# A change to a kernel

A Trainium2 kernel in raw Bass. Each change is traced through the code before it is run; then its result is given, and at the end why.

## The inputs

From the reference program:

~~~python
kernel_name = 'mk_prb_d1_jaxref_r8_d59b60'
_drawn_inputs = setup_inputs
def setup_inputs(seed: int=0):
    np.random.seed(seed)
    _w = jnp.asarray
    def _L0_attn_setup():
        import jax, jax.numpy as jnp
        import numpy as np
        N_HEADS = 16
        ROPE_BASE = 10000.0
        def _rope_tables(seq_len, d_head, dtype):
            inv_freq = 1.0 / ROPE_BASE ** (jnp.arange(0, d_head, 2, dtype=jnp.float32) / d_head)
            t = jnp.arange(seq_len, dtype=jnp.float32)
            freqs = t[:, None] * inv_freq[None, :]
            return (jnp.cos(freqs).astype(dtype), jnp.sin(freqs).astype(dtype))
        def _apply_rope(x, cos, sin):
            half = x.shape[-1] // 2
            x1, x2 = (x[..., :half], x[..., half:])
            return jnp.concatenate([x1 * cos - x2 * sin, x2 * cos + x1 * sin], axis=-1)
        key = jax.random.key(seed)
        k1, k2, k3 = jax.random.split(key, 3)
        d_model = 128
        x = jax.random.normal(k1, (2, 256, d_model), dtype=jnp.float32)
        w_qkv = jax.random.normal(k2, (d_model, 3 * d_model), dtype=jnp.float32) * d_model ** (-0.5)
        w_out = jax.random.normal(k3, (d_model, d_model), dtype=jnp.float32) * d_model ** (-0.5)
        return {'x': x, 'w_qkv': w_qkv, 'w_out': w_out}
    _L0_attn_in = _L0_attn_setup()
    def _L0_ffn_setup():
        import jax, jax.numpy as jnp
        import numpy as np
        D_MODEL = 128
        D_FF = 512
        NUM_EXPERTS = 8
        B, N = (16, 128)
        key = jax.random.key(seed)
        ks = jax.random.split(key, 7)
        s_in = 1.0 / np.sqrt(D_MODEL)
        s_ff = 1.0 / np.sqrt(D_FF)
        return {'x': jax.random.normal(ks[0], (B, N, D_MODEL), dtype=jnp.float32), 'Wr': jax.random.uniform(ks[1], (D_MODEL, NUM_EXPERTS), jnp.float32, -s_in, s_in), 'br': jax.random.uniform(ks[2], (NUM_EXPERTS,), jnp.float32, -s_in, s_in), 'W1': jax.random.uniform(ks[3], (NUM_EXPERTS, D_MODEL, D_FF), jnp.float32, -s_in, s_in), 'b1': jax.random.uniform(ks[4], (NUM_EXPERTS, D_FF), jnp.float32, -s_in, s_in), 'W2': jax.random.uniform(ks[5], (NUM_EXPERTS, D_FF, D_MODEL), jnp.float32, -s_ff, s_ff), 'b2': jax.random.uniform(ks[6], (NUM_EXPERTS, D_MODEL), jnp.float32, -s_ff, s_ff)}
    _L0_ffn_in = _L0_ffn_setup()
    _d = {'L0_attn_x': _L0_attn_in['x'], 'L0_attn_w_qkv': _L0_attn_in['w_qkv'], 'L0_attn_w_out': _L0_attn_in['w_out'], 'L0_ffn_Wr': _L0_ffn_in['Wr'], 'L0_ffn_br': _L0_ffn_in['br'], 'L0_ffn_W1': _L0_ffn_in['W1'], 'L0_ffn_b1': _L0_ffn_in['b1'], 'L0_ffn_W2': _L0_ffn_in['W2'], 'L0_ffn_b2': _L0_ffn_in['b2']}
    _x0 = _d['L0_attn_x']
    _d['L0_attn_x'] = jax.random.normal(jax.random.fold_in(jax.random.key(seed), 1), (16, 512, 128), dtype=_x0.dtype)
    del _x0
    return _d
def setup_inputs(seed=0):
    import zlib
    import numpy as np
    out = dict(_drawn_inputs(seed))
    spreads = {}
    factors = {'L0_ffn_b1': 3.023}
    for name, (base, spread) in spreads.items():
        noise = np.random.default_rng([zlib.crc32(name.encode()), seed]).standard_normal(out[name].shape)
        drawn = base * np.exp(spread * noise) if base else spread * noise
        out[name] = jnp.asarray(drawn.astype(out[name].dtype))
    for name, factor in factors.items():
        out[name] = (out[name] * factor).astype(out[name].dtype)
    return out
~~~

## The kernel

This version passes the check below. Parts that the changes do not touch are left out, as marked.

~~~python
import concourse.bass as bass
from concourse import mybir
from contextlib import ExitStack
def layernorm_attention_moe_kernel(
    nc: bass.Bass,
    x: bass.AP,
    w_qkv: bass.AP,
    w_out: bass.AP,
    Wr: bass.AP,
    br: bass.AP,
    W1: bass.AP,
    b1: bass.AP,
# ... lines 13 to 24 left out
):
# ... lines 26 to 32 left out
    B, S, D = x.shape
    E, _, F = W1.shape
    H = 16
    DH = D // H
    SCALE = float(DH) ** -0.5
    EPS = 1e-5
    TT = S // 128
    FC = F // 128
    KB = 64
    NBLK = S // KB
    PH = 4
    SLOTS = 18
    BANK = 512
    HALF_COLS = 4 * S
    RUNS = [(0, 0, 3), (1, 24, 2), (2, 40, 1)]
    M_ROW = 6 * DH
    ROWS = M_ROW + 3
    ROW_GROUP = 64
    def pieces(chunk):
# ... lines 52 to 54 left out
        return [(chunk % 2, j, 0)] + ([(chunk % 2, 8 - j, S - KB * j)] if j else [])
    PLACE = {(pp, j): (c, col) for c in range(9) for pp, j, col in pieces(c)}
    GAPS = 12
    def cluster(c):
        k = 3 * (c // 2)
# ... lines 60 to 66 stand in the diff
    def masked_after(half, group):
        return half * N_MASK // 2 + 2 * sum(GROUP_OPS[:group + 1])
# ... lines 69 to 78 left out
    def at(n_per_row, b, off, j):
        if isinstance(b, tuple):
            return b[0] * (2 * n_per_row) + ((b[1] + off) * n_per_row + j + 1)
        return min((b + off) * n_per_row + j + 1, B * n_per_row)
    def later(value):
        return not isinstance(value, int) or value > 0
# ... lines 85 to 92 left out
    with ctx:
        def sb(name, shape, dt):
            return ctx.enter_context(nc.sbuf_tensor(name, shape, dt))
        def sem(name):
            return ctx.enter_context(nc.semaphore(name))
        q_stack = [sb(f"q_stack{i}", [128, 2 * HALF_COLS], bf16) for i in range(2)]
# ... lines 99 to 101 left out
        x_in = sb("x_in", [128, TT, D], fp32)
        x_res = sb("x_res", [128, TT, D], fp32)
        out_sb = sb("out_sb", [128, TT, D], fp32)
        xnT = [sb(f"xnT{i}", [128, S], fp32) for i in range(2)]
        x_sum = sb("x_sum", [128, 1], fp32)
        stats = sb("stats", [128, TT, 6], fp32)
        mean_var = sb("mean_var", [128, TT, 2], fp32)
        var_eps = sb("var_eps", [128, TT], fp32)
        rstd = sb("rstd", [128, TT], fp32)
        minus_half = sb("minus_half", [128, TT], fp32)
        rope_a = sb("rope_a", [128, 2, S], fp32)
        rope_b = sb("rope_b", [128, 2, S], fp32)
# ... lines 114 to 120 stand in the diff
        denom = sb("denom", [128, S], fp32)
        recip = sb("recip", [128, 4 * 16], fp32)
        hT = sb("hT", [128, FC, S], fp32)
        ffn = [sb(f"ffn{i}", [128, TT, D], fp32) for i in range(2)]
        resid = sb("resid", [128, TT, D], fp32)
        w1_sb = sb("w1_sb", [128, F], fp32)
        w1_hi = sb("w1_hi", [128, F], fp32r)
# ... lines 128 to 134 left out
        xnT_hi = [sb(f"xnT_hi{i}", [128, S], fp32r) for i in range(2)]
# ... lines 136 to 142 left out
        ident = sb("ident", [128, 128], fp32)
# ... lines 144 to 146 left out
        ring_ps = [ctx.enter_context(nc.psum_tensor(f"ring_ps{i}", [128, 2 * BANK], fp32)) for i in range(3)]
        pv_ps = ctx.enter_context(nc.psum_tensor("pv_ps", [128, BANK], fp32))
        misc_ps = ctx.enter_context(nc.psum_tensor("misc_ps", [128, BANK], fp32))
# ... lines 150 to 153 left out
        w_ready = sem("w_ready")
# ... lines 155 to 158 left out
        stats_done = sem("stats_done")
        aggr_done = sem("aggr_done")
# ... lines 161 to 164 left out
        xnT_done = sem("xnT_done")
        hi_done = sem("hi_done")
        lo_done = sem("lo_done")
        w1_hi_done = sem("w1_hi_done")
# ... lines 169 to 173 left out
        expert_loaded = sem("expert_loaded")
        proj_done = sem("proj_done")
        rope_done = sem("rope_done")
# ... lines 177 to 181 left out
        parts_written = [[sem(f"{qk}_written{h}") for h in range(2)] for qk in "qk"]
        stack_loaded = [sem(f"stack_loaded{h}") for h in range(2)]
        max_mm_done = sem("max_mm_done")
        block_max_done = sem("block_max_done")
# ... lines 186 to 191 stand in the diff
        masked = sem("masked")
        v_ps_done = sem("v_ps_done")
        v_done = sem("v_done")
        pv_done = sem("pv_done")
        pv_copied = sem("pv_copied")
        pv_written = sem("pv_written")
        gathered = sem("gathered")
        recip_done = sem("recip_done")
        recip_written = sem("recip_written")
        recip_spread = sem("recip_spread")
        attn_done = sem("attn_done")
        proj_out_done = sem("proj_out_done")
        residual_done = sem("residual_done")
        out_done = sem("out_done")
        ffn1_done = sem("ffn1_done")
        relu_done = sem("relu_done")
        ffn2_done = sem("ffn2_done")
        ffn_done = sem("ffn_done")
        stored = sem("stored")
        def proj_bank(b, i):
            return ring_ps[i // 2][:, BANK * (i % 2):BANK * (i % 2) + BANK] if b == -3 else misc_ps[:, :]
        def scores_buf(k):
# ... lines 214 to 219 stand in the diff
                step(b, b % 2, lambda off, b=b: 0 <= b + off < B)
        @block.sync
        def _(sp):
            sp.dma_start(x_in[:, :, :], x_v[0, :, :, :]).then_inc(x_loaded, 16)
            sp.dma_start(ident[:, :], ident_dram).then_inc(ident_loaded, 16)
# ... lines 225 to 235 left out
            for i in range(2):
                for g in range(2):
                    sp.dma_start(k_stack[i][ROW_GROUP * g + M_ROW:ROW_GROUP * g + ROWS, :],
                                 ones_dram[:, 0:2 * HALF_COLS]).then_inc(stack_const, 16)
            def write_parts(b, qk):
                split = value(sp, at(2, b, 2, qk))
                for half in range(2):
                    if qk == 0 and later(v := at(LOADS, b, 1, LOADS - 1)):
                        sp.wait_ge(stack_loaded[half], v)
                    if half == 0:
# ... lines 246 to 257 stand in the diff
                        to = slice(ROW_GROUP * g + row, ROW_GROUP * g + row + n * DH)
                        if qk == 0:
                            sp.dma_start(q_stack[par][to, cols],
                                         src[:, q_part:q_part + 1, :].to_broadcast([DH, n, HALF_COLS]))\
# ... lines 262 to 280 stand in the diff
                sp.wait_ge(const_loaded, CONSTS)
                if later(first):
                    sp.wait_ge(ffn_done, first)
# ... lines 284 to 288 left out
                sp.dma_start(w2_sb[1 - par][:, :, :], W2[e, :, :].rearrange("(c p) d -> p c d", p=128))\
                  .then_inc(expert_loaded, 16)
                with nc.allow_non_contiguous_dma(reason="a bias value per partition"):
                    sp.dma_start(b1_sb[1 - par][:, :], b1[e, :].rearrange("(c p) -> p c", p=128))\
                      .then_inc(expert_loaded, 16)
                    sp.dma_start(b2_sb[1 - par][:, :], b2[e, :].unsqueeze(0).to_broadcast([128, D]))\
                      .then_inc(expert_loaded, 16)
            def step(b, par, has):
# ... lines 297 to 321 stand in the diff
                if has(3):
                    load_experts(b, par)
            rows(sp, step)
            sp.wait_ge(stored, 16 * B)
        @block.gpsimd
        def _(pool):
            pool.memset(minus_half[:, :], -0.5).then_inc(half_ready, 1)
            pool.wait_ge(half_ready, 1)
            def fill_pads():
                pads = [(0, 8, 8, 1.0), (0, 16, 16, 0.0), (64, 0, 16, 0.0), (64, 24, 8, 1.0)]
                pool.wait_ge(rstd_done, 1)
                for n in range(8):
                    first, col, width, fill = pads[n % 4]
# ... lines 335 to 338 left out
            def diagonals(group, r):
                heads = slice(64 * r, 64 * r + 64)
# ... lines 341 to 362 left out
            def residual(b, par):
                pool.wait_ge(ffn_done, at(1, b, -1, 0))
                pool.wait_ge(res_loaded, at(16, b, -1, 15))
                if later(v := at(1, b, -2, 0)):
                    pool.wait_ge(out_done, v)
                pool.tensor_tensor(resid[:, :, :], ffn[1 - par][:, :, :], x_res[:, :, :], ALU.add)\
                    .then_inc(residual_done, 1)
# ... lines 370 to 375 stand in the diff
            def rest_of_xnT(b, par):
                pool.wait_ge(hi_done, at(1, b, 3, 0))
                pool.tensor_tensor(xnT_lo[1 - par][:, :], xnT[1 - par][:, :], xnT_hi[1 - par][:, :],
                                   ALU.subtract).then_inc(lo_done, 1)
            def normalise(b):
                pool.wait_ge(recip_spread, at(16, b, -1, 15))
                pool.tensor_tensor(numer[:, :], numer[:, :], denom[:, :], ALU.mult).then_inc(attn_done, 1)
            def rotate(b, qk):
                pool.wait_ge(rope_done, at(4, b, 2, 2 * qk + 1))
                pool.tensor_tensor(rope_a[:, qk, :], rope_a[:, qk, :], rope_b[:, qk, :], ALU.add)\
                    .then_inc(rotated, 1)
            def rest(b, qk):
                pool.wait_ge(part0_done, at(2, b, 2, qk))
                pool.tensor_tensor(rope_b[:, qk, :], rope_a[:, qk, :], parts[:, qk, 0, :], ALU.subtract)\
                    .then_inc(rest_done, 1)
            def last_part(b, qk):
                pool.wait_ge(part1_done, at(2, b, 2, qk))
                pool.tensor_tensor(parts[:, qk, 2, :], rope_b[:, qk, :], parts[:, qk, 1, :], ALU.subtract)\
# ... lines 394 to 423 stand in the diff
        @block.scalar
        def _(act):
# ... lines 426 to 428 left out
            def exp(b, k):
                act.wait_ge(scores_done, at(SLOTS, b, 0, k))
                last = k % 9 // 2
# ... lines 432 to 435 left out
            def copy_pv(b, off, half):
                act.wait_ge(pv_done, at(N_PV, b, off, 5 * half + 4))
                if half == 0 and later(v := at(32, b, off - 1, 31)):
                    act.wait_ge(pv_written, v)
                nc.scalar.activation(pv_sb[:, half, :], pv_ps[:, :], ACT.Copy).then_inc(pv_copied, 1)
            def write_pv(b, off, half):
                act.wait_ge(pv_copied, at(2, b, off, half))
# ... lines 443 to 459 stand in the diff
                  .then_inc(relu_done, 1)
            def copy_v(b, par):
# ... lines 462 to 464 left out
                for r in range(2):
                    nc.scalar.activation(
                        v_pad[1 - par][64 * r:64 * r + 64, :, :, 16 * r:16 * r + 8],
                        misc_ps[64 * r:64 * r + 64, :].rearrange("k (j p d) -> k j p d", j=NBLK, d=DH),
                        ACT.Copy).then_inc(v_done, 1)
            def copy_xnT(b, par):
                if later(v := at(1, b, 2, 0)):
                    act.wait_ge(route_ps_done, v)
# ... lines 473 to 478 stand in the diff
                if i == 0 and later(v := at(16, b, 1, 15)):
                    for half in range(2):
                        act.wait_ge(parts_written[qk][half], v)
                nc.scalar.activation(parts[:, qk, i, :], src[:, qk, :], ACT.Copy)\
# ... lines 483 to 500 stand in the diff
                        if has(2):
                            part(b, 0, 0)
                        if has(1):
                            relu(b, 1, 1 - par, 3)
# ... lines 505 to 530 stand in the diff
        @block.tensor
        def _(pe):
            pe.wait_ge(ident_loaded, 16)
            def slot_cols(half, r, pp):
                return half * HALF_COLS + (2 * r + pp) * S
            def scores(b, par, k, has):
# ... lines 537 to 546 left out
                for pp, j, col in pieces(chunk):
                    for g in range(2):
                        heads = slice(ROW_GROUP * g, ROW_GROUP * g + ROWS)
# ... lines 550 to 556 left out
            def max_scores(b, par, k, has):
# ... lines 558 to 578 left out
                for i, (pp, j, col) in enumerate(here):
                    width = S - KB * j
                    for g in range(2):
                        heads = slice(ROW_GROUP * g, ROW_GROUP * g + M_ROW)
                        for r in range(2):
                            c = slot_cols(half, r, pp)
                            last = nc.tensor.matmul(
                                max_buf(k)[64 * r:64 * r + 64, BANK * g + col:BANK * g + col + width],
                                q_stack[1 - par][heads, c + width - KB:c + width],
                                k_stack[1 - par][heads, c:c + width],
                                start=False, stop=i == n - 1, skip_group_check=True)
                last.then_inc(max_mm_done, 1)
            def pv(b, off, par, half, i):
                if i == 0:
                    pe.wait_ge(v_done, at(2, b, off, 1))
# ... lines 594 to 602 stand in the diff
                pe.wait_ge(masked, at(N_MASK, b, off, masked_after(half, i) - 1))
                for j in PV_PARTS[i]:
                    for p in range(PH):
                        ch, col = PLACE[p % 2, j]
                        col += BANK * (p // 2)
                        last = nc.tensor.matmul(pv_ps[32 * p:32 * p + 32, KB * j:S],
                                                v_pad[par][:, j, PH * half + p, :],
                                                probs[:, ch, col:col + S - KB * j],
                                                start=(j == 0), stop=(j == 4), skip_group_check=True)
                last.then_inc(pv_done, 1)
            def transpose_max(b, off, half):
                pe.wait_ge(row_max_done, at(16, b, off, 8 * half + 7))
                if later(v := at(2, b, off - 1, half)):
                    pe.wait_ge(pv_copied, v)
                for r in range(2):
                    last = nc.tensor.matmul(pv_ps[32 * r:32 * r + 32, 0:KB],
                                            row_max[:, half, :, :].rearrange("q p i -> q (p i)"),
                                            ident[:, KB * r:KB * r + KB], start=True, stop=True)
                last.then_inc(maxT_done, 1)
# ... lines 622 to 625 left out
            def project(b, off, par, i):
                if i == 0 or b == -3:
                    pe.wait_ge(lo_done, at(1, b, off, 0))
                split_product(proj_bank(b, i), w_rope_hi[:, i, :], w_rope_lo[:, i, :], par).then_inc(proj_done, 1)
# ... lines 630 to 634 left out
            def ffn2(b, par):
                pe.wait_ge(relu_done, at(FC, b, 1, FC - 1))
                for t in range(TT):
                    for c in range(FC):
                        last = nc.tensor.matmul(misc_ps[:, 128 * t:128 * t + 128],
                                                hT[:, c, 128 * t:128 * t + 128], w2_sb[1 - par][:, c, :],
                                                start=(c == 0), stop=(c == FC - 1))
                last.then_inc(ffn2_done, 1)
# ... lines 643 to 670 left out
            def misc(b, par, c, has):
# ... lines 672 to 691 left out
                if c == 4 and has(2) and b != -2:
                    pe.wait_ge(relu_done, at(FC, b, 1, 3))
                    project(b, 2, par, 3)
                if c == 5 and has(1):
                    if has(2):
                        pe.wait_ge(rope_done, at(4, b, 2, 3))
# ... lines 698 to 745 stand in the diff
                    for what, k in cluster(c):
                        if what == "s" and has(0):
# ... lines 748 to 750 left out
                    if c in PV_GAP and has(PV_GAP[c][0]):
                        off, half, i = PV_GAP[c]
                        pv(b, off, par if off == 0 else 1 - par, half, i)
                    misc(b, par, c, has)
            rows(pe, step)
        @block.vector
        def _(dve):
            def order_weights():
                w_rope = hT[:, :, 0:D]
                dve.wait_ge(const_loaded, CONSTS)
                for qk in range(2):
# ... lines 762 to 779 left out
            def row_maxima(b, off, half):
                dve.wait_ge(block_max_done, at(SLOTS, b, off, 9 * half + 8))
                for j in range(NBLK):
                    chunk, col = PLACE[0, j]
                    n, a = NBLK - j, col // KB
                    if chunk == 8:
                        src = block_max[:, half, 8, :].rearrange("q (g p a) -> q g p a", g=2, p=2)
                    else:
                        src = block_max[:, half, chunk:chunk + 2, :].rearrange("q p (g a) -> q g p a", g=2)[:, :, :, a:a + n]
                    dst = row_max[:, half, :, NBLK - 1 - j].rearrange("q (g p) -> q g p", g=2)
                    nc.vector.tensor_reduce(dst, src, AX.X, ALU.max).then_inc(row_max_done, 1)
            def split_max(b, off, half):
                mT = pv_ps[0:64, 0:KB]
                if later(v := at(M_LOADS, b, off - 1, M_LOADS - 1)):
# ... lines 794 to 807 stand in the diff
                if later(v := at(2, b, off - 1, i // 2)):
                    dve.wait_ge(part2_done, v)
                nc.vector.tensor_tensor(dst[:, i // 2, :], proj_bank(b, i), table[:, :], ALU.mult)\
                  .then_inc(rope_done, 1)
# ... lines 812 to 827 left out
            def top_expert(b):
# ... lines 829 to 831 left out
                if later(v := at(64, b, 2, 63)):
                    dve.wait_ge(expert_loaded, v)
                nc.vector.max_index(route_idx[:, :], route_max[:, :], route[:, :]).then_inc(expert_done, 1)
            def reciprocals(b):
                dve.wait_ge(gathered, at(32, b, -1, 31))
                nc.vector.reciprocal(recip[:, :], recip[:, :]).then_inc(recip_done, 1)
            def ln_stats(b, off):
# ... lines 839 to 849 stand in the diff
                for t in range(TT):
                    nc.vector.tensor_scalar(x_in[:, t, :], x_in[:, t, :], mean_var[:, t, 0:1], rstd[:, t:t + 1],
                                            ALU.subtract, ALU.mult).then_inc(xn_done, 1)
            def add_bias(b, par):
                dve.wait_ge(ffn2_done, at(1, b, 1, 0))
                if later(v := at(1, b, -1, 0)):
                    dve.wait_ge(residual_done, v)
                nc.vector.tensor_tensor(ffn[1 - par][:, :, :],
                                        misc_ps[:, :].rearrange("p (t d) -> p t d", d=D),
                                        b2_sb[1 - par][:, :].unsqueeze(1).to_broadcast([128, TT, D]),
                                        ALU.add).then_inc(ffn_done, 1)
            def add_residual(b):
                dve.wait_ge(proj_out_done, at(1, b, -1, 0))
                dve.wait_ge(residual_done, at(1, b, -1, 0))
                if later(v := at(16, b, -2, 15)):
                    dve.wait_ge(stored, v)
                nc.vector.tensor_tensor(out_sb[:, :, :], misc_ps[:, :].rearrange("p (t d) -> p t d", d=D),
# ... lines 867 to 878 stand in the diff
                            rope(b, 2, 1)
                    if c == 2:
                        if has(0):
                            split_max(b, 0, 1)
# ... lines 883 to 919 stand in the diff
_OUTS = [((16, 512, 128), 'float32')]
def _constants():
# ... lines 922 to 924 left out
    S, DH, KB, MASKED = 512, 8, 64, -1e30
    ident = np.eye(128, dtype=np.float32)
# ... lines 927 to 955 left out
    args.append(nc.dram_tensor("pv_dram", (256, 512), _mybir.dt.float32, kind="Internal").ap())
# ... lines 957 to 960 left out
~~~

## The check

Each version is built for the chip and then run in the instruction-level simulator with its race detector on. The run must end, and the outputs must be finite and agree with the reference within bounds. A version can fail by a data race, a semaphore race, a deadlock, NaN or inf, wrong values, a read of memory that it has not written, or a refusal by the build. The simulator fills memory that was never written with NaN and refuses most reads of bytes that still belong to an earlier tile. The race detector takes semaphore waits and drains, with what follows from them, as order. Queue order serves between TensorE's matmuls and transposes, except in the row-tile case below; on another engine it does not order a compute instruction's write after an earlier compute instruction's read, whatever the distance. It also counts as data races, when nothing orders them, two engines on one PSUM bank and 32-partition quadrant, reads included; two matmuls from different row tiles of one tiling mode into one bank and quadrant; and two Pool instructions in which different Q7 cores both read or both write the same 16 partitions, the cores being counted from each operand's start partition. A wait on an engine's compute instruction covers its earlier compute instructions. Most reads of SBUF or PSUM bytes last written under another tensor's name are refused, padding included.

## Change 1, to the kernel above

~~~diff
--- before.py
+++ after.py
@@ -60,7 +60,7 @@
         return [("s", k), ("m", k), ("s", k + 1)] if c % 2 == 0 else [("m", k + 1), ("s", k + 2), ("m", k + 2)]
     def chunks(kind, c):
         return [k for what, k in cluster(c) if what == kind]
-    GROUP_GAP = {1: (0, 0), 2: (0, 1), 3: (0, 2), 4: (0, 3), 5: (0, 4),
+    GROUP_GAP = {1: (0, 0), 2: (0, 1), 3: (0, 2), 4: (0, 3),
                  6: (1, 0), 8: (1, 1), 9: (1, 2), 10: (1, 3), 11: (1, 4)}
     GROUP_OPS = [1, 2, 2, 2, 1]
     N_MASK = 2 * 2 * sum(GROUP_OPS)
@@ -114,7 +114,7 @@
         parts = sb("parts", [128, 2, 3, S], bf16)
         block_max = sb("block_max", [128, 2, 9, 16], fp32)
         row_max = sb("row_max", [128, 2, PH, NBLK], fp32)
-        m_rest = sb("m_rest", [64, KB], fp32)
+        m_rest = sb("m_rest", [64, 2, KB], fp32)
         m_parts = sb("m_parts", [64, 2, 3, KB], bf16)
         pv_sb = sb("pv_sb", [128, 2, S], fp32)
         numer = sb("numer", [128, S], fp32)
@@ -186,6 +186,7 @@
         row_max_done = sem("row_max_done")
         maxT_done = sem("maxT_done")
         m_split = sem("m_split")
+        m_last = sem("m_last")
         m_rows_loaded = [sem(f"m_rows_loaded{h}") for h in range(2)]
         scores_done = sem("scores_done")
         exp_done = sem("exp_done")
@@ -214,6 +215,10 @@
             return ring_ps[2 * k % 3]
         def max_buf(k):
             return ring_ps[(2 * k + 1) % 3]
+        def m_rows(half, par, part, r):
+            col = half * HALF_COLS + 2 * S * r
+            return (q_stack[par][M_ROW + part:128:ROW_GROUP, col:col + 2 * S].rearrange("g (a q) -> g a q", q=KB),
+                    m_parts[32 * r:32 * r + 32, half, part, :])
         block = ctx.enter_context(nc.Block())
         def rows(eng, step):
             for b in range(-3, B + 1):
@@ -246,12 +251,12 @@
                         sp.wait_ge(part2_done, split)
                     sp.dma_start(parts_view((q_parts_dram, k_parts_dram)[qk], half),
                                  parts[64 * half:64 * half + 64, qk, :, :]).then_inc(parts_written[qk][half], 16)
-            def load_stack(b, off, half, par, last_use, qk):
+            def load_stack(b, off, half, par, last_use, qk, groups=(0, 1)):
                 if later(last_use):
                     sp.wait_ge(scores_done, last_use)
                 sp.wait_ge(parts_written[qk][half], at(16, b, off, 15))
                 cols = slice(half * HALF_COLS, (half + 1) * HALF_COLS)
-                for g in range(2):
+                for g in groups:
                     src = (q_parts_dram, k_parts_dram)[qk][half, 0:3 * DH, g * HALF_COLS:(g + 1) * HALF_COLS]\
                         .rearrange("(c d) n -> d c n", c=3)
                     for q_part, row, n in RUNS:
@@ -262,19 +267,26 @@
                               .then_inc(stack_loaded[half], 16)
                         else:
                             sp.dma_start(k_stack[par][to, cols], src[:, 0:n, :]).then_inc(stack_loaded[half], 16)
-            def load_m_rows(b, off, half, par):
-                sp.wait_ge(m_split, at(8, b, off, 4 * half + 3))
+            def load_m_rows(b, half, par):
+                sp.wait_ge(m_last, at(2, b, 0, half))
                 for part in range(3):
                     for r in range(2):
-                        col = half * HALF_COLS + 2 * S * r
-                        sp.dma_start(q_stack[par][M_ROW + part:128:ROW_GROUP, col:col + 2 * S]
-                                     .rearrange("g (a q) -> g a q", q=KB), m_parts[32 * r:32 * r + 32, half, part, :])\
-                          .then_inc(m_rows_loaded[half], 16)
+                        sp.dma_start(*m_rows(half, par, part, r)).then_inc(m_rows_loaded[half], 16)
             def gather(b, off):
                 sp.wait_ge(pv_written, at(32, b, off, 31))
                 heads = pv_dram.rearrange("(h e d) n -> h e d n", e=2, d=DH)
                 sp.dma_start(recip[:, :], heads[:, 1, 0, :]).then_inc(gathered, 16)
                 sp.dma_start(numer[:, :], heads[:, 0, :, :]).then_inc(gathered, 16)
+            def write_recips(b):
+                heads = pv_dram.rearrange("(h e d) n -> h e d n", e=2, d=DH)
+                sp.wait_ge(recip_done, at(1, b, -1, 0))
+                sp.dma_start(heads[:, 1, 0, :], recip[:, :]).then_inc(recip_written, 16)
+            def spread_recips(b):
+                heads = pv_dram.rearrange("(h e d) n -> h e d n", e=2, d=DH)
+                sp.wait_ge(recip_written, at(16, b, -1, 15))
+                if later(v := at(1, b, -2, 0)):
+                    sp.wait_ge(attn_done, v)
+                sp.dma_start(denom[:, :], heads[:, 1, 0:1, :].to_broadcast([16, DH, S])).then_inc(recip_spread, 16)
             def load_experts(b, par):
                 first, second = value(sp, at(1, b, 1, 0)), value(sp, at(1, b, 3, 0))
                 split = value(sp, at(1, b, 2, 0)) if b != -3 else None
@@ -297,25 +309,28 @@
                 if has(1):
                     for qk in range(2):
                         load_stack(b, 1, 1, 1 - par, at(SLOTS, b, -1, 17), qk)
-                if has(-1):
+                if has(0):
+                    load_m_rows(b, 1, par)
+                if has(-1) and b != B:
                     gather(b, -1)
-                if has(0):
-                    load_m_rows(b, 0, 1, par)
-                if has(2):
-                    write_parts(b, 0)
-                    load_stack(b, 2, 0, par, at(SLOTS, b, 0, 8), 0)
-                    write_parts(b, 1)
                 if has(0):
                     if later(v := at(1, b, -1, 0)):
                         sp.wait_ge(residual_done, v)
                     sp.dma_start(x_res[:, :, :], x_v[row(b, 0), :, :, :]).then_inc(res_loaded, 16)
+                if has(2):
+                    write_parts(b, 0)
+                if has(-1) and b != B:
+                    write_recips(b)
                 if has(4):
                     sp.wait_ge(xnT_ps_done, at(1, b, 3, 0))
                     sp.dma_start(x_in[:, :, :], x_v[row(b, 4), :, :, :]).then_inc(x_loaded, 16)
+                if has(-1) and b != B:
+                    spread_recips(b)
                 if has(2):
+                    load_stack(b, 2, 0, par, at(SLOTS, b, 0, 8), 0, (0,))
+                    write_parts(b, 1)
+                    load_stack(b, 2, 0, par, at(SLOTS, b, 0, 8), 0, (1,))
                     load_stack(b, 2, 0, par, at(SLOTS, b, 0, 8), 1)
-                if has(1):
-                    load_m_rows(b, 1, 0, 1 - par)
                 if has(-1):
                     sp.wait_ge(out_done, at(1, b, -1, 0))
                     sp.dma_start(out_v[row(b, -1), :, :, :], out_sb[:, :, :]).then_inc(stored, 16)
@@ -370,6 +385,10 @@
             def deviations(b):
                 pool.wait_ge(var_done, at(1, b, 3, 0))
                 pool.tensor_tensor(rstd[:, :], var_eps[:, :], minus_half[:, :], ALU.pow).then_inc(rstd_done, 1)
+            def last_of_max(b, off, half):
+                pool.wait_ge(m_split, at(6, b, off, 3 * half + 2))
+                pool.tensor_tensor(m_parts[:, half, 2, :], m_rest[:, half, :], m_parts[:, half, 1, :], ALU.subtract)\
+                    .then_inc(m_last, 1)
             def rest_of_w1(b):
                 pool.wait_ge(w1_hi_done, at(1, b, 2, 0))
                 pool.tensor_tensor(w1_lo[:, :], w1_sb[:, :], w1_hi[:, :], ALU.subtract).then_inc(w1_lo_done, 1)
@@ -394,30 +413,36 @@
                     .then_inc(part2_done, 1)
             def step(b, par, has):
                 for c in range(GAPS):
+                    if c == 0 and has(3):
+                        deviations(b)
                     if c == 0 and has(-1):
                         residual(b, par)
+                    if c == 2 and has(0):
+                        last_of_max(b, 0, 1)
+                    if c == 5 and has(2):
+                        if b != -2:
+                            rotate(b, 1)
+                        last_part(b, 0)
+                    if c == 6 and has(2) and b != -2:
+                        rest(b, 1)
+                    if c == 6 and has(0):
+                        mask_group(b, 0, 4)
+                    if c == 7 and has(2) and b != -2:
+                        last_part(b, 1)
+                    if c in GROUP_GAP and has(0):
+                        mask_group(b, *GROUP_GAP[c])
                     if c == 1 and has(2):
                         rotate(b, 0)
-                    if c == 5 and has(2) and b != -2:
-                        rotate(b, 1)
-                    if c == 5 and has(3):
-                        deviations(b)
-                    if c == 6 and has(2):
-                        if b != -2:
-                            rest(b, 1)
-                        last_part(b, 0)
-                        if b != -2:
-                            last_part(b, 1)
-                    if c in GROUP_GAP and has(0):
-                        mask_group(b, *GROUP_GAP[c])
                     if c == 3 and has(2):
                         rest(b, 0)
-                    if c == 6 and has(2):
+                    if c == 7 and has(3):
+                        rest_of_xnT(b, par)
+                    if c == 7 and has(2):
                         rest_of_w1(b)
-                    if c == 8 and has(-1):
+                    if c == 8 and has(1):
+                        last_of_max(b, 1, 0)
+                    if c == 9 and has(-1) and b != B:
                         normalise(b)
-                    if c == 9 and has(3):
-                        rest_of_xnT(b, par)
                     if c == 7 and b == -3:
                         fill_pads()
             rows(pool, step)
@@ -443,17 +468,6 @@
                 if half == 0 and later(v := at(16, b, off - 1, 15)):
                     act.wait_ge(recip_spread, v)
                 nc.scalar.dma_start(pv_dram[128 * half:128 * half + 128, :], pv_sb[:, half, :]).then_inc(pv_written, 16)
-            def write_recips(b):
-                heads = pv_dram.rearrange("(h e d) n -> h e d n", e=2, d=DH)
-                act.wait_ge(recip_done, at(1, b, -1, 0))
-                nc.scalar.dma_start(heads[:, 1, 0, :], recip[:, :]).then_inc(recip_written, 16)
-            def spread_recips(b):
-                heads = pv_dram.rearrange("(h e d) n -> h e d n", e=2, d=DH)
-                act.wait_ge(recip_written, at(16, b, -1, 15))
-                if later(v := at(1, b, -2, 0)):
-                    act.wait_ge(attn_done, v)
-                nc.scalar.dma_start(denom[:, :], heads[:, 1, 0:1, :].to_broadcast([16, DH, S]))\
-                  .then_inc(recip_spread, 16)
             def relu(b, off, par, c):
                 act.wait_ge(ffn1_done, at(FC, b, off, c))
                 nc.scalar.activation(hT[:, c, :], misc_ps[:, :], ACT.Relu, bias=b1_sb[par][:, c:c + 1])\
@@ -473,6 +487,11 @@
                 act.wait_ge(xnT_ps_done, at(1, b, 3, 0))
                 nc.scalar.activation(xnT[1 - par][:, :], misc_ps[:, :], ACT.Identity, accum_out=x_sum[:, :])\
                   .then_inc(xnT_done, 1)
+            def load_m_rows(b, par, parts_of):
+                act.wait_ge(m_last, at(2, b, 1, 0))
+                for part in parts_of:
+                    for r in range(2):
+                        nc.scalar.dma_start(*m_rows(0, 1 - par, part, r)).then_inc(m_rows_loaded[0], 16)
             def part(b, qk, i):
                 src = rope_a if i == 0 else rope_b
                 act.wait_ge(rotated if i == 0 else rest_done, at(2, b, 2, qk))
@@ -483,18 +502,19 @@
                   .then_inc(part0_done if i == 0 else part1_done, 1)
             def step(b, par, has):
                 for c in range(GAPS):
-                    if c == 6 and has(2):
-                        part(b, 1, 0)
-                    if c == 9 and has(3):
-                        act.wait_ge(xnT_done, at(1, b, 3, 0))
-                        nc.scalar.activation(xnT_hi[1 - par][:, :], xnT[1 - par][:, :], ACT.Copy).then_inc(hi_done, 1)
+                    if c == 7:
+                        if has(3):
+                            copy_xnT(b, par)
+                        if has(2):
+                            part(b, 1, 1)
                     if has(0):
                         for k in chunks("s", c):
                             exp(b, k)
                     if c == 1:
                         if has(-1):
                             copy_pv(b, -1, 1)
-                            write_pv(b, -1, 1)
+                            if b != B:
+                                write_pv(b, -1, 1)
                         if has(1):
                             relu(b, 1, 1 - par, 2)
                     if c == 3:
@@ -505,26 +525,29 @@
                     if c == 4 and has(2):
                         part(b, 0, 1)
                     if c == 5:
-                        if has(-1):
-                            write_recips(b)
+                        if has(2):
+                            part(b, 1, 0)
                         if has(1):
                             copy_v(b, par)
-                    if c == 6:
-                        if has(-1):
-                            spread_recips(b)
-                        if has(2):
-                            part(b, 1, 1)
-                            act.wait_ge(expert_loaded, at(64, b, 2, 63))
-                            nc.scalar.activation(w1_hi[:, :], w1_sb[:, :], ACT.Copy).then_inc(w1_hi_done, 1)
                     if c == 7:
                         if has(0):
                             copy_pv(b, 0, 0)
                         if has(3):
-                            copy_xnT(b, par)
+                            act.wait_ge(xnT_done, at(1, b, 3, 0))
+                            nc.scalar.activation(xnT_hi[1 - par][:, :], xnT[1 - par][:, :], ACT.Copy)\
+                              .then_inc(hi_done, 1)
+                        if has(2):
+                            act.wait_ge(expert_loaded, at(64, b, 2, 63))
+                            nc.scalar.activation(w1_hi[:, :], w1_sb[:, :], ACT.Copy).then_inc(w1_hi_done, 1)
                     if c == 8 and has(2):
                         relu(b, 2, par, 0)
-                    if c == 9 and has(0):
-                        write_pv(b, 0, 0)
+                    if c == 9:
+                        if has(0) and b != B - 1:
+                            write_pv(b, 0, 0)
+                        if has(1):
+                            load_m_rows(b, par, (0,))
+                    if c == 10 and has(1):
+                        load_m_rows(b, par, (1, 2))
                     if c == 11 and has(2):
                         relu(b, 2, par, 1)
             rows(act, step)
@@ -594,9 +617,9 @@
                     if later(v := at(2, b, off, half - 1)):
                         pe.wait_ge(pv_copied, v)
                     if half == 0:
-                        pe.wait_ge(m_split, at(8, b, 0, 5))
+                        pe.wait_ge(m_split, at(6, b, 0, 4))
                     else:
-                        if later(v := at(8, b, 1, 1)):
+                        if later(v := at(6, b, 1, 1)):
                             pe.wait_ge(m_split, v)
                         if later(v := at(1, b, 3, 0)):
                             pe.wait_ge(route_done, v)
@@ -698,48 +721,51 @@
                     else:
                         pe.wait_ge(relu_done, at(FC, b, 1, 3))
                     project_v(par)
-                if c == 6 and has(1):
-                    pe.wait_ge(v_done, at(2, b, 1, 1))
-                    ffn2(b, par)
-                if c == 7 and has(3):
+                if c == 6 and has(3):
                     if has(1):
-                        pe.wait_ge(ffn_done, at(1, b, 1, 0))
+                        pe.wait_ge(v_done, at(2, b, 1, 1))
                     elif has(2):
                         pe.wait_ge(xnT_done, at(1, b, 2, 0))
                     transpose_x(b)
+                if c == 7 and has(1):
+                    if has(3):
+                        pe.wait_ge(xnT_done, at(1, b, 3, 0))
+                    else:
+                        pe.wait_ge(v_done, at(2, b, 1, 1))
+                    ffn2(b, par)
                 if c == 8:
                     if has(1):
                         transpose_max(b, 1, 0)
                     if has(3):
                         score_experts(b)
                     if has(2):
-                        if has(3):
+                        if has(1):
+                            pe.wait_ge(ffn_done, at(1, b, 1, 0))
+                        else:
                             pe.wait_ge(xnT_done, at(1, b, 3, 0))
-                        else:
-                            pe.wait_ge(ffn_done, at(1, b, 1, 0))
                         ffn1(b, 2, par, 0)
-                if c == 9 and has(-1):
-                    if has(2):
+                if c == 9 and has(3):
+                    if b == -3:
+                        pe.wait_ge(w_ready, 14)
+                    else:
+                        pe.wait_ge(relu_done, at(FC, b, 2, 0))
+                    for i in range(4 if b == -3 else 1):
+                        project(b, 3, 1 - par, i)
+                if c == 10 and has(-1):
+                    if has(3):
+                        pe.wait_ge(rope_done, at(4, b, 3, 0))
+                    elif has(2):
                         pe.wait_ge(relu_done, at(FC, b, 2, 0))
                     elif has(1):
                         pe.wait_ge(ffn_done, at(1, b, 1, 0))
                     else:
                         pe.wait_ge(out_done, at(1, b, -2, 0))
                     project_out(b)
-                if c == 10 and has(3):
-                    if b == -3:
-                        pe.wait_ge(w_ready, 14)
-                    elif has(-1):
+                if c == 11 and has(2):
+                    if has(-1):
                         pe.wait_ge(out_done, at(1, b, -1, 0))
                     else:
-                        pe.wait_ge(relu_done, at(FC, b, 2, 0))
-                    for i in range(4 if b == -3 else 1):
-                        project(b, 3, 1 - par, i)
-                if c == 11 and has(2):
-                    if has(3):
                         pe.wait_ge(rope_done, at(4, b, 3, 0))
-                    else:
-                        pe.wait_ge(out_done, at(1, b, -1, 0))
                     ffn1(b, 2, par, 1)
             def step(b, par, has):
                 for c in range(GAPS):
@@ -794,14 +820,11 @@
                     dve.wait_ge(m_rows_loaded[half], v)
                 dve.wait_ge(maxT_done, at(2, b, off, half))
                 nc.vector.tensor_scalar(m_parts[:, half, 0, :], mT, -1.0, None, ALU.mult).then_inc(m_split, 1)
-                dve.wait_ge(m_split, at(8, b, off, 4 * half))
-                nc.vector.scalar_tensor_tensor(out=m_rest[:, :], in0=mT, scalar=-1.0, in1=m_parts[:, half, 0, :],
+                dve.wait_ge(m_split, at(6, b, off, 3 * half))
+                nc.vector.scalar_tensor_tensor(out=m_rest[:, half, :], in0=mT, scalar=-1.0, in1=m_parts[:, half, 0, :],
                                                op0=ALU.mult, op1=ALU.subtract).then_inc(m_split, 1)
-                dve.wait_ge(m_split, at(8, b, off, 4 * half + 1))
-                nc.vector.tensor_copy(m_parts[:, half, 1, :], m_rest[:, :]).then_inc(m_split, 1)
-                dve.wait_ge(m_split, at(8, b, off, 4 * half + 2))
-                nc.vector.tensor_tensor(m_parts[:, half, 2, :], m_rest[:, :], m_parts[:, half, 1, :],
-                                        ALU.subtract).then_inc(m_split, 1)
+                dve.wait_ge(m_split, at(6, b, off, 3 * half + 1))
+                nc.vector.tensor_copy(m_parts[:, half, 1, :], m_rest[:, half, :]).then_inc(m_split, 1)
             def rope(b, off, i):
                 dve.wait_ge(proj_done, at(4, b, off, i))
                 dst, table = ((rope_a, cosT), (rope_b, sinT))[i % 2]
@@ -839,11 +862,11 @@
                 dve.wait_ge(x_loaded, at(16, b, off, 15))
                 for t in range(TT):
                     nc.vector.bn_stats(stats[:, t, :], x_in[:, t, :]).then_inc(stats_done, 1)
-            def ln_variances(b):
+            def ln_variances(b, off):
                 for t in range(TT):
-                    dve.wait_ge(stats_done, at(TT, b, 3, t))
+                    dve.wait_ge(stats_done, at(TT, b, off, t))
                     nc.vector.bn_aggr(mean_var[:, t, :], stats[:, t, :]).then_inc(aggr_done, 1)
-                dve.wait_ge(aggr_done, at(TT, b, 3, TT - 1))
+                dve.wait_ge(aggr_done, at(TT, b, off, TT - 1))
                 nc.vector.tensor_scalar(var_eps[:, :], mean_var[:, :, 1], EPS, None, ALU.add).then_inc(var_done, 1)
             def ln_apply(b):
                 dve.wait_ge(rstd_done, at(1, b, 3, 0))
@@ -867,12 +890,13 @@
                                         resid[:, :, :], ALU.add).then_inc(out_done, 1)
             def step(b, par, has):
                 for c in range(GAPS):
-                    for n, k in enumerate(chunks("m", c)):
-                        if has(1):
+                    if has(1):
+                        for k in chunks("m", c):
                             block_maxima(b, k)
-                        if c == 5 and n == 0 and has(-1):
-                            reciprocals(b)
                     if c == 0:
+                        if b == -3:
+                            ln_stats(b, 3)
+                            ln_variances(b, 3)
                         if has(0):
                             row_maxima(b, 0, 1)
                         if has(2) and b != -2:
@@ -883,37 +907,36 @@
                         if has(2) and b != -2:
                             rope(b, 2, 2)
                     if c == 4:
-                        if b == -3:
-                            ln_stats(b, 3)
                         if has(3):
-                            ln_variances(b)
+                            ln_apply(b)
                         if b == -2:
                             first_k_parts()
-                        if has(2) and b != -2:
+                        elif has(2):
                             rope(b, 2, 3)
                     if c == 6:
-                        if has(1):
-                            row_maxima(b, 1, 0)
-                        if has(3):
-                            ln_apply(b)
                         if b == -3:
                             order_weights()
-                        if has(1):
-                            add_bias(b, par)
+                        if has(-1) and b != B:
+                            reciprocals(b)
+                    if c == 7 and has(1):
+                        row_maxima(b, 1, 0)
+                        add_bias(b, par)
                     if c == 8:
                         if has(1):
                             split_max(b, 1, 0)
                         if has(3):
                             router(b)
-                    if c == 9 and has(-1):
-                        add_residual(b)
+                    if c == 9 and has(3):
+                        for i in range(4 if b == -3 else 1):
+                            rope(b, 3, i)
                     if c == 10:
                         if has(3):
-                            for i in range(4 if b == -3 else 1):
-                                rope(b, 3, i)
                             top_expert(b)
                         if has(4):
                             ln_stats(b, 4)
+                            ln_variances(b, 4)
+                        if has(-1):
+                            add_residual(b)
             rows(dve, step)
 _INS = ['L0_attn_x', 'L0_attn_w_qkv', 'L0_attn_w_out', 'L0_ffn_Wr', 'L0_ffn_br', 'L0_ffn_W1', 'L0_ffn_b1',
         'L0_ffn_W2', 'L0_ffn_b2']
~~~

### Trace

**Step 1, inventory.**
- `GROUP_GAP`: entry 5 goes; mask group (0,4) moves to Pool gap 6.
- `m_rest` gains a half axis; `m_last` and `m_rows` are new.
- SP: `load_stack` takes `groups`; `load_m_rows` (half 1) waits on `m_last`; `write_recips` and `spread_recips` arrive, with `gather` and both of these under `b != B`.
- Pool: `last_of_max` is new; `deviations`, `rotate`, `rest`, `last_part` and `rest_of_xnT` move; `normalise` moves to gap 9 under `b != B`.
- ACT: recip DMAs leave; `load_m_rows` half 0 arrives; `copy_xnT`, `part` and the `w1_hi` copy move; `write_pv` is gated by `b != B` and `b != B - 1`.
- PE: `m_split` indices go from 8 to 6 per image; `transpose_x`, `ffn2`, `project_out` and `project` change gaps, with new `misc_ps` waits.
- DVE: `split_max` makes three increments; `ln_variances(b, 4)` runs at gap 10; `reciprocals` is under `b != B`; `add_residual` moves to gap 10.

**Step 2, m_split numbering.** Per image, half 0 makes increments 1..3 and half 1 makes 4..6. PE waits `at(6, b, 0, 4)`: for b=0 that is 5, the second op of half 1 and the last to read `mT` in PSUM. `at(6, b, 1, 1)` at b=0 is 8, the second op of image 1 half 0. Both stand for the same ops as the old 6 and 10. Pool's `at(6, b, off, 3 * half + 2)` gives 3 and 6, the `tensor_copy` results.

**Step 3, m_rest and m_parts reuse.** Could DVE overwrite `m_rest[:, half, :]` while Pool still reads it? DVE first waits `m_rows_loaded[half]` for the previous image. Those DMAs waited `m_last`, which Pool's subtract increments. That chain orders both the `m_rest` read and the third `m_parts` write. Pool's operands all start at partition 0 and lie in SBUF.

**Step 4, half-0 m rows from ACT.** They write `q_stack[1 - par]` rows 48..50 and 112..114, last read by scores of image b-1. ACT waits `m_last >= at(2, b, 1, 0)`, which follows `m_split`, `maxT_done` and PE's gap-8 transpose; the earlier scores precede that on PE. Semaphore `m_rows_loaded[0]` is now incremented only by ACT and `[1]` only by SP, so their counts do not mix.

**Step 5, layer norm shifted a row.** `var_done`: row -3 gap 0 gives 1, gap 10 gives 2; row -2 `deviations` waits 2. Can `mean_var` be overwritten at gap 10 under `ln_apply`'s reads? `dve.wait_ge(x_loaded, ...)` follows SP's load, which waited `xnT_ps_done`; PE's transpose consumes the `xn_done` results. `var_eps` is free because `ln_apply` waited `rstd_done`. `rstd` is rewritten only after `var_done`, which covers the earlier apply.

**Step 6, misc_ps, middle row.** The order is `project_v`, copied (`v_done`); `transpose_x`, copied (`xnT_done`); `ffn2`, read (`ffn_done`); `ffn1`, read (`relu_done`); `project`, read (`rope_done`); `project_out`, read (`out_done`); `ffn1`. Each PE write waits on the preceding reader. Row -2 has neither image -1 nor -3: `transpose_x` takes `xnT_done` of row -3, and `ffn1` takes `xnT_done` of row -2.

**Step 7, middle-row waits.** Does Pool gap 7 close a cycle? `last_part(b, 1)` needs ACT's second part, which sits behind `copy_xnT`, which needs PE gap 6. A PV of half 0 group 4 needs Pool gap 6. That needs exp slot 8 (ACT gap 5) and `part(b, 1, 0)` (ACT gap 5), whose `rotated` comes from Pool gap 5. All of these lie earlier. SP's `write_recips` follows DVE gap 6, and `spread_recips` precedes ACT's gap-9 `write_pv`. For row -2, `ln_apply` precedes `first_k_parts`, so PE's transpose can proceed; the body of `first_k_parts` is left out.

**Step 8, split stack load.** The q load as groups (0,) then (1,) keeps the same number of DMAs on `stack_loaded[0]`. `write_parts(b, 0)` still waits, half by half, the loads of image b+1 before that half of either parts buffer is rewritten.

**Step 9, the last rows.** B is 16. Rows run `for b in range(-3, B + 1)`, and `has(-1)` is `0 <= b - 1 < 16`, so rows 1..16 finish images 0..15. Row 16 finishes image 15. Which new lines make its attention output?
- ACT at row 15: `if has(0) and b != B - 1: write_pv(b, 0, 0)` skips half 0.
- ACT at row 16: `if b != B: write_pv(b, -1, 1)` skips half 1.
- SP at row 16: `gather`, `write_recips` and `spread_recips` are all skipped, as is DVE's `reciprocals`.
- Pool at row 16: `if c == 9 and has(-1) and b != B: normalise(b)` is skipped.

No added line supplies another path from `pv_sb` to `numer` for image 15. The only printed increment of `attn_done` is in `normalise`, now run for rows 1..15, so it ends at 15; before the change it ended at 16.

**Step 10, who needs the sixteenth.** PE at row 16 still reaches `if c == 10 and has(-1)` and calls `project_out(b)`. Its body is left out. It has to consume the normalised attention of image b-1, which Pool writes in place in `numer`. The passing version needs a Pool-to-PE wait there, naturally `attn_done >= at(1, b, -1, 0)`, which is 16 at row 16. With the semaphore fixed at 15, PE stops. DVE's `add_residual` then waits `proj_out_done`, SP waits `out_done`, and SP's closing `sp.wait_ge(stored, 16 * B)` wants 256 while 240 have arrived. If the unseen wait were absent, PE's read of `numer` would be unordered against Pool's write, a data race, and image 15 would be projected from image 14's `numer`.

**Step 11, weighing.** The reordered middle rows close. The missing tail is certain on every schedule: image 15 cannot get its own attention result. The ordinary guard on `project_out` turns that into a wait that nothing satisfies, met at row 16. A data race is the fallback only if the unseen body does not wait. A hang is forecast. The change as a whole is an elaborate reschedule, though its skipped tail resembles an experiment.

Verdict before the run: it deadlocks (chance of passing: 5 in 100).

### Result

The version deadlocked.

~~~text
DeadlockException: Deadlock detected!
simulate(): machine quiescent with 21 timeline(s) still parked — deadlock:
  Core 0: PE is stuck at I-14297 (Matmult, kernel.py:691): attn_done (Sem158) is 15 and must be >= 16. Everything found on this core that adds to it has run; PL I-3428 (TensorTensor, kernel.py:401) is the last in program order.
  Core 0: PL is stuck at I-16187 (EventSemaphore, just after kernel.py:383): barrier_Pool_Activation_PE_DVE_SP_gather (Sem96) is 1 and must be >= 4. SP I-16184 (Drain, just after kernel.py:336) would add 1, but comes 2 instructions after I-1517, where SP is stuck; 2 more instructions would add to it.
  Core 0: DVE is stuck at I-16171 (EventSemaphore, just before kernel.py:889): proj_out_done (Sem159) is 15 and must be >= 16. PE I-14300 (Matmult, kernel.py:691) would add 1, but comes 3 instructions after I-14297, where PE is stuck.
  Core 0: ACT is stuck at I-16179 (EventSemaphore, just after kernel.py:465): barrier_Pool_Activation_PE_DVE_SP_release (Sem97) is 0 and must be >= 1. PL I-16188 (EventSemaphore) would add 4, but comes 1 instruction after I-16187, where PL is stuck.
  Core 0:
~~~

## Trying a fix

Steps 9 and 10 found this fault. PE's line has `attn_done` at 15 where 16 is needed, with every printed increment already run; DVE waits behind it on `proj_out_done`. A repair must run all seven gated calls for image 15, not `normalise` alone. The message is cut.

~~~diff
--- before.py
+++ after.py
@@ -312,5 +312,5 @@
                 if has(0):
                     load_m_rows(b, 1, par)
-                if has(-1) and b != B:
+                if has(-1):
                     gather(b, -1)
                 if has(0):
@@ -320,10 +320,10 @@
                 if has(2):
                     write_parts(b, 0)
-                if has(-1) and b != B:
+                if has(-1):
                     write_recips(b)
                 if has(4):
                     sp.wait_ge(xnT_ps_done, at(1, b, 3, 0))
                     sp.dma_start(x_in[:, :, :], x_v[row(b, 4), :, :, :]).then_inc(x_loaded, 16)
-                if has(-1) and b != B:
+                if has(-1):
                     spread_recips(b)
                 if has(2):
@@ -442,5 +442,5 @@
                     if c == 8 and has(1):
                         last_of_max(b, 1, 0)
-                    if c == 9 and has(-1) and b != B:
+                    if c == 9 and has(-1):
                         normalise(b)
                     if c == 7 and b == -3:
@@ -514,6 +514,5 @@
                         if has(-1):
                             copy_pv(b, -1, 1)
-                            if b != B:
-                                write_pv(b, -1, 1)
+                            write_pv(b, -1, 1)
                         if has(1):
                             relu(b, 1, 1 - par, 2)
@@ -543,5 +542,5 @@
                         relu(b, 2, par, 0)
                     if c == 9:
-                        if has(0) and b != B - 1:
+                        if has(0):
                             write_pv(b, 0, 0)
                         if has(1):
@@ -917,5 +916,5 @@
                         if b == -3:
                             order_weights()
-                        if has(-1) and b != B:
+                        if has(-1):
                             reciprocals(b)
                     if c == 7 and has(1):
~~~

In row 16 the chain is `write_pv`, `gather`, `reciprocals`, `write_recips`, `spread_recips`, `normalise`, `project_out`, with each engine meeting its part in that order. `attn_done` then reaches 16 and `stored` 256. Buffer reuse follows the same waits as in rows 1 to 15. The main risk is a race or a wrong value in the reordered middle rows that the deadlock hid, above all around left-out waits. The printed orders close, so a pass is likely. Chance of passing: 86 in 100.

The patched version passed the check.

The pass, not repeated on a chip, confirms the restored tail together; no hunk ran alone. The patch cures the fault with data and increment. It gives up the change's skipping of image 15's DRAM round trip. "A repair must run all seven gated calls" is too strong: another path giving image 15's normalised attention and the increment would serve. "In row 16" is false for half 0's `write_pv`, issued in row 15.

## Why change 1 failed

The rule comes from the code and the message: a `wait_ge` passes only once the semaphore has reached its value, so a producer must run, or be replaced, for every image whose consumer runs. Before the change `has(-1)` alone gated both `normalise(b)` and `project_out(b)`, so producer and consumer ran in the same rows.

A chip would be harmed too, by this arithmetic (not run): no instruction raises `attn_done` past 15, and the Trainium skill's page "Debugging Trainium Hangs" lists unsatisfiable semaphore waits as a cause of hangs.

The trace in hindsight. Steps 9 and 10 decided it. Step 10 inferred the `attn_done` wait in the left-out body of `project_out`; the message settles it. Its 240 of 256 for `stored` agrees with 15 times 16, though the truncated message does not show SP's count. Step 7 left the body of `first_k_parts` open; it is unchanged in the patched version, whose pass shows no fault there. Step 11's remark that the skipped tail resembles an experiment was a guess, and no run bears on it. Its judgement that the middle rows close is borne out by the pass, which keeps their new order.

To carry over. When a change guards off a producer for the last iteration, count its semaphore's final value and compare it with every consumer that still runs there. Then look for a replacement that supplies both the data and the increment.
